# Local attention: score banks and probability tiles regrouped from one per window to one per head of a pair, with the first-tile mask and the value mix adapted

A Trainium2 kernel in raw Bass, reviewed for correctness before it was run.

## The reference

~~~python
import numpy as np
import jax
import jax.numpy as jnp
def _softmax(x, axis=-1):
    return jax.nn.softmax(x, axis=axis)
def _gelu(x):
    return jax.nn.gelu(x, approximate=True)
def _silu(x):
    return jax.nn.silu(x)
def _sigmoid(x):
    return jax.nn.sigmoid(x)
def _layernorm(x, axis=-1, eps=1e-05):
    m = jnp.mean(x, axis=axis, keepdims=True)
    v = jnp.var(x, axis=axis, keepdims=True)
    return (x - m) / jnp.sqrt(v + eps)
def _scatter_add(tgt, idx, src, axis=0):
    return tgt.at[idx].add(src)
def _segment_sum(src, seg, n):
    return jax.ops.segment_sum(src, seg, n)
kernel_name = 'mk_macaron_d1_jaxref_r8_d9ecf7'
def setup_inputs(seed: int=0):
    np.random.seed(seed)
    _w = jnp.asarray
    def _L0_attn_setup():
        import jax, jax.numpy as jnp
        import numpy as np
        D_OUT = 128
        key = jax.random.key(seed)
        k1, k2 = jax.random.split(key)
        x = jax.random.normal(k1, (4, 256, 128), dtype=jnp.float32)
        W_qkv = jax.random.normal(k2, (128, 3 * D_OUT), dtype=jnp.float32) * 0.02
        return {'x': x, 'W_qkv': W_qkv}
    _L0_attn_in = _L0_attn_setup()
    def _L0_ffn_setup():
        import jax, jax.numpy as jnp
        import numpy as np
        DIM = 128
        DEPTH = 2
        HEADS = 8
        DIM_HEAD = 64
        WINDOW = 64
        INNER = HEADS * DIM_HEAD
        HID = int(DIM * 4 * 2 / 3)
        B, N = (2, 1024)
        QK_SCALE = 8.0
        def shift_token(t):
            t1, t2 = jnp.split(t, 2, axis=-1)
            t2 = jnp.pad(t2, ((0, 0), (1, 0), (0, 0)))[:, :-1]
            return jnp.concatenate([t1, t2], axis=-1)
        def l2norm(t):
            return t / jnp.clip(jnp.linalg.norm(t, axis=-1, keepdims=True), 1e-12)
        def rotate_half(x):
            x1, x2 = jnp.split(x, 2, axis=-1)
            return jnp.concatenate([-x2, x1], axis=-1)
        def rotary_xpos(q, k):
            n = q.shape[-2]
            half_idx = jnp.arange(0, DIM_HEAD, 2, dtype=jnp.float32)
            inv_freq = 1.0 / 10000.0 ** (half_idx / DIM_HEAD)
            t = jnp.arange(n, dtype=jnp.float32)
            freqs = t[:, None] * inv_freq[None, :]
            freqs = jnp.concatenate([freqs, freqs], axis=-1)
            base = (half_idx + 0.4 * DIM_HEAD) / (1.4 * DIM_HEAD)
            power = (t - n // 2) / float(WINDOW // 2)
            scale = base[None, :] ** power[:, None]
            scale = jnp.concatenate([scale, scale], axis=-1)
            cos, sin = (jnp.cos(freqs), jnp.sin(freqs))
            q = q * cos * scale + rotate_half(q) * sin * scale
            k = k * cos / scale + rotate_half(k) * sin / scale
            return (q, k)
        def local_attention(q, k, v):
            b, h, n, d = q.shape
            w = n // WINDOW
            bq = q.reshape(b, h, w, WINDOW, d) * QK_SCALE
            bk = k.reshape(b, h, w, WINDOW, d)
            bv = v.reshape(b, h, w, WINDOW, d)
            def look_around(t):
                p = jnp.pad(t, ((0, 0), (0, 0), (1, 0), (0, 0), (0, 0)))
                return jnp.concatenate([p[:, :, :w], p[:, :, 1:]], axis=3)
            bk, bv = (look_around(bk), look_around(bv))
            bt = jnp.arange(n).reshape(w, WINDOW)
            btp = jnp.pad(bt, ((1, 0), (0, 0)), constant_values=-1)
            btk = jnp.concatenate([btp[:w], btp[1:]], axis=1)
            sim = jnp.einsum('bhwid,bhwjd->bhwij', bq, bk)
            i = bt[:, :, None]
            j = btk[:, None, :]
            mask = (i < j) | (i > j + WINDOW) | (j == -1)
            sim = jnp.where(mask, -jnp.finfo(sim.dtype).max, sim)
            attn = jax.nn.softmax(sim, axis=-1)
            out = jnp.einsum('bhwij,bhwjd->bhwid', attn, bv)
            return out.reshape(b, h, n, d)
        def _layer(x, wqkv, qs, ksc, wo, lg, lb, w1, b1, w2, b2):
            b, n, _ = x.shape
            h = shift_token(x)
            qkv = h @ wqkv
            q, k, v = jnp.split(qkv, 3, axis=-1)
            to_heads = lambda t: t.reshape(b, n, HEADS, DIM_HEAD).transpose(0, 2, 1, 3)
            q, k, v = (to_heads(q), to_heads(k), to_heads(v))
            q = l2norm(q) * qs
            k = l2norm(k) * ksc
            q, k = rotary_xpos(q, k)
            o = local_attention(q, k, v)
            o = o.transpose(0, 2, 1, 3).reshape(b, n, INNER)
            x = x + o @ wo
            h = shift_token(x)
            mu = h.mean(-1, keepdims=True)
            var = h.var(-1, keepdims=True)
            h = (h - mu) / jnp.sqrt(var + 1e-05) * lg + lb
            h = h @ w1 + b1
            a, g = jnp.split(h, 2, axis=-1)
            h = a * jax.nn.gelu(g, approximate=False)
            x = x + h @ w2 + b2
            return x
        key = jax.random.key(seed)
        ks = jax.random.split(key, 6)
        return {'x': jax.random.normal(ks[0], (B, N, DIM), jnp.float32), 'wqkv': jax.random.normal(ks[1], (DEPTH, DIM, 3 * INNER), jnp.float32) * 0.02, 'q_scale': jnp.ones((DEPTH, DIM_HEAD), jnp.float32), 'k_scale': jnp.ones((DEPTH, DIM_HEAD), jnp.float32), 'wo': jax.random.normal(ks[2], (DEPTH, INNER, DIM), jnp.float32) * 0.02, 'ln_g': jnp.ones((DEPTH, DIM), jnp.float32), 'ln_b': jnp.zeros((DEPTH, DIM), jnp.float32), 'w1': jax.random.normal(ks[3], (DEPTH, DIM, 2 * HID), jnp.float32) * 0.02, 'b1': jnp.zeros((DEPTH, 2 * HID), jnp.float32), 'w2': jax.random.normal(ks[4], (DEPTH, HID, DIM), jnp.float32) * 0.02, 'b2': jnp.zeros((DEPTH, DIM), jnp.float32)}
    _L0_ffn_in = _L0_ffn_setup()
    _d = {'L0_attn_x': _L0_attn_in['x'], 'L0_attn_W_qkv': _L0_attn_in['W_qkv'], 'L0_ffn_wqkv': _L0_ffn_in['wqkv'], 'L0_ffn_q_scale': _L0_ffn_in['q_scale'], 'L0_ffn_k_scale': _L0_ffn_in['k_scale'], 'L0_ffn_wo': _L0_ffn_in['wo'], 'L0_ffn_ln_g': _L0_ffn_in['ln_g'], 'L0_ffn_ln_b': _L0_ffn_in['ln_b'], 'L0_ffn_w1': _L0_ffn_in['w1'], 'L0_ffn_b1': _L0_ffn_in['b1'], 'L0_ffn_w2': _L0_ffn_in['w2'], 'L0_ffn_b2': _L0_ffn_in['b2']}
    _x0 = _d['L0_attn_x']
    _d['L0_attn_x'] = jax.random.normal(jax.random.fold_in(jax.random.key(seed), 1), (4, 1024, 128), dtype=_x0.dtype)
    del _x0
    return _d
def reference(L0_attn_x, L0_attn_W_qkv, L0_ffn_wqkv, L0_ffn_q_scale, L0_ffn_k_scale, L0_ffn_wo, L0_ffn_ln_g, L0_ffn_ln_b, L0_ffn_w1, L0_ffn_b1, L0_ffn_w2, L0_ffn_b2):
    def _L0_attn_ref(x, W_qkv):
        import jax, jax.numpy as jnp
        import numpy as np
        D_OUT = 128
        B, N, _ = x.shape
        scale = D_OUT ** 0.5
        qkv = jnp.einsum('bnd,de->bne', x, W_qkv)
        q, k, v = jnp.split(qkv, 3, axis=-1)
        scores = jnp.einsum('bnd,bmd->bnm', q, k) / scale
        causal = jnp.triu(jnp.ones((N, N), dtype=bool), k=1)
        scores = jnp.where(causal, -jnp.inf, scores)
        attn = jax.nn.softmax(scores, axis=-1)
        return jnp.einsum('bnm,bmd->bnd', attn, v)
    def _L0_ffn_ref(x, wqkv, q_scale, k_scale, wo, ln_g, ln_b, w1, b1, w2, b2):
        import jax, jax.numpy as jnp
        import numpy as np
        DIM = 128
        DEPTH = 2
        HEADS = 8
        DIM_HEAD = 64
        WINDOW = 64
        INNER = HEADS * DIM_HEAD
        HID = int(DIM * 4 * 2 / 3)
        B, N = (2, 1024)
        QK_SCALE = 8.0
        def shift_token(t):
            t1, t2 = jnp.split(t, 2, axis=-1)
            t2 = jnp.pad(t2, ((0, 0), (1, 0), (0, 0)))[:, :-1]
            return jnp.concatenate([t1, t2], axis=-1)
        def l2norm(t):
            return t / jnp.clip(jnp.linalg.norm(t, axis=-1, keepdims=True), 1e-12)
        def rotate_half(x):
            x1, x2 = jnp.split(x, 2, axis=-1)
            return jnp.concatenate([-x2, x1], axis=-1)
        def rotary_xpos(q, k):
            n = q.shape[-2]
            half_idx = jnp.arange(0, DIM_HEAD, 2, dtype=jnp.float32)
            inv_freq = 1.0 / 10000.0 ** (half_idx / DIM_HEAD)
            t = jnp.arange(n, dtype=jnp.float32)
            freqs = t[:, None] * inv_freq[None, :]
            freqs = jnp.concatenate([freqs, freqs], axis=-1)
            base = (half_idx + 0.4 * DIM_HEAD) / (1.4 * DIM_HEAD)
            power = (t - n // 2) / float(WINDOW // 2)
            scale = base[None, :] ** power[:, None]
            scale = jnp.concatenate([scale, scale], axis=-1)
            cos, sin = (jnp.cos(freqs), jnp.sin(freqs))
            q = q * cos * scale + rotate_half(q) * sin * scale
            k = k * cos / scale + rotate_half(k) * sin / scale
            return (q, k)
        def local_attention(q, k, v):
            b, h, n, d = q.shape
            w = n // WINDOW
            bq = q.reshape(b, h, w, WINDOW, d) * QK_SCALE
            bk = k.reshape(b, h, w, WINDOW, d)
            bv = v.reshape(b, h, w, WINDOW, d)
            def look_around(t):
                p = jnp.pad(t, ((0, 0), (0, 0), (1, 0), (0, 0), (0, 0)))
                return jnp.concatenate([p[:, :, :w], p[:, :, 1:]], axis=3)
            bk, bv = (look_around(bk), look_around(bv))
            bt = jnp.arange(n).reshape(w, WINDOW)
            btp = jnp.pad(bt, ((1, 0), (0, 0)), constant_values=-1)
            btk = jnp.concatenate([btp[:w], btp[1:]], axis=1)
            sim = jnp.einsum('bhwid,bhwjd->bhwij', bq, bk)
            i = bt[:, :, None]
            j = btk[:, None, :]
            mask = (i < j) | (i > j + WINDOW) | (j == -1)
            sim = jnp.where(mask, -jnp.finfo(sim.dtype).max, sim)
            attn = jax.nn.softmax(sim, axis=-1)
            out = jnp.einsum('bhwij,bhwjd->bhwid', attn, bv)
            return out.reshape(b, h, n, d)
        def _layer(x, wqkv, qs, ksc, wo, lg, lb, w1, b1, w2, b2):
            b, n, _ = x.shape
            h = shift_token(x)
            qkv = h @ wqkv
            q, k, v = jnp.split(qkv, 3, axis=-1)
            to_heads = lambda t: t.reshape(b, n, HEADS, DIM_HEAD).transpose(0, 2, 1, 3)
            q, k, v = (to_heads(q), to_heads(k), to_heads(v))
            q = l2norm(q) * qs
            k = l2norm(k) * ksc
            q, k = rotary_xpos(q, k)
            o = local_attention(q, k, v)
            o = o.transpose(0, 2, 1, 3).reshape(b, n, INNER)
            x = x + o @ wo
            h = shift_token(x)
            mu = h.mean(-1, keepdims=True)
            var = h.var(-1, keepdims=True)
            h = (h - mu) / jnp.sqrt(var + 1e-05) * lg + lb
            h = h @ w1 + b1
            a, g = jnp.split(h, 2, axis=-1)
            h = a * jax.nn.gelu(g, approximate=False)
            x = x + h @ w2 + b2
            return x
        for l in range(DEPTH):
            x = _layer(x, wqkv[l], q_scale[l], k_scale[l], wo[l], ln_g[l], ln_b[l], w1[l], b1[l], w2[l], b2[l])
        return x
    x = L0_attn_x
    x = x + 0.5 * _L0_ffn_ref(_layernorm(x, axis=-1), L0_ffn_wqkv, L0_ffn_q_scale, L0_ffn_k_scale, L0_ffn_wo, L0_ffn_ln_g, L0_ffn_ln_b, L0_ffn_w1, L0_ffn_b1, L0_ffn_w2, L0_ffn_b2)
    x = x + _L0_attn_ref(_layernorm(x, axis=-1), L0_attn_W_qkv)
    x = x + 0.5 * _L0_ffn_ref(_layernorm(x, axis=-1), L0_ffn_wqkv, L0_ffn_q_scale, L0_ffn_k_scale, L0_ffn_wo, L0_ffn_ln_g, L0_ffn_ln_b, L0_ffn_w1, L0_ffn_b1, L0_ffn_w2, L0_ffn_b2)
    return x
_drawn_inputs = setup_inputs
def setup_inputs(seed=0):
    import zlib
    import numpy as np
    out = dict(_drawn_inputs(seed))
    spreads = {'L0_ffn_q_scale': (1.0, 0.6),
     'L0_ffn_k_scale': (1.0, 0.6),
     'L0_ffn_ln_g': (1.0, 0.6),
     'L0_ffn_ln_b': (0.0, 0.8),
     'L0_ffn_b1': (0.0, 0.8),
     'L0_ffn_b2': (0.0, 0.1)}
    factors = {'L0_attn_W_qkv': 3.968,
     'L0_ffn_wqkv': 3.344,
     'L0_ffn_wo': 3.315,
     'L0_ffn_w1': 5.291,
     'L0_ffn_w2': 5.211}
    for name, (base, spread) in spreads.items():
        noise = np.random.default_rng([zlib.crc32(name.encode()), seed]).standard_normal(out[name].shape)
        drawn = base * np.exp(spread * noise) if base else spread * noise
        out[name] = jnp.asarray(drawn.astype(out[name].dtype))
    for name, factor in factors.items():
        out[name] = (out[name] * factor).astype(out[name].dtype)
    return out
~~~

## The kernel before

This version passed the check below.

Parts that the change does not touch are left out, as marked.

~~~python
import numpy as np
import concourse.bass as bass
from concourse import mybir
from contextlib import ExitStack
SEQS, N_TOK, D = 4, 1024, 128
P = 128
TILES = N_TOK // P
GROUP = 4
GROUPS = TILES // GROUP
LAYERS = 2
HEADS, HEAD_D, WINDOW = 8, 64, 64
HALF = HEAD_D // 2
INNER = HEADS * HEAD_D
PAIRS = HEADS // 2
HID = int(D * 4 * 2 / 3)
HID_CHUNKS = [(0, 128), (128, 128), (256, HID - 256)]
N_CHUNKS = len(HID_CHUNKS)
B2_ROW = HID - 256
STEPS = 2 * LAYERS * TILES
LN_EPS = 1e-5
NORM2_MIN = 1e-24
MASKED = -1e30
SCORE_SCALE = float(D) ** -0.5
BANKS = 8
PAIR = 2
LOOK = 2
OFFSET = 3
SLOTS = 4
K_SLOTS = 2
W1_COLS = HID + N_CHUNKS * P
SET_UP = 2 + 6 * LAYERS
LOADS = 6
ZEROED = 13
# ... lines 34 to 179 left out
def build(nc, x_in, out, w):
    fp32, fp32r, bf16 = mybir.dt.float32, mybir.dt.float32r, mybir.dt.bfloat16
    ALU, ACT, AX = mybir.AluOpType, mybir.ActivationFunctionType, mybir.AxisListType
    ORDER = stage_order()
# ... lines 184 to 186 left out
    with ctx:
        def sb(name, shape, dt=fp32):
            return ctx.enter_context(nc.sbuf_tensor(name, shape, dt))
        first_sem = []
        def sem(name):
            s = ctx.enter_context(nc.semaphore(name))
# ... lines 193 to 228 left out
        banks = [ctx.enter_context(nc.psum_tensor(f"bank{i}", [P, 512], fp32)) for i in range(BANKS)]
# ... lines 230 to 268 left out
        def read_by(what, s, m):
# ... lines 270 to 294 left out
            }[kind]
        def bank(what, q, m):
            return banks[fill[what, q.s, m] % BANKS]
        def take_bank(pe, what, q, m):
            k = fill[what, q.s, m]
            if k >= BANKS:
                pe.wait_ge(*read_by(*fills[k - BANKS]))
            return banks[k % BANKS]
        def filled(ins, what, q, m):
            ins.then_inc(full[fill[what, q.s, m] % BANKS], 1)
        def wait_full(eng, what, q, m):
# ... lines 306 to 313 left out
        def _(sp):
# ... lines 315 to 322 left out
            with sp.Fori(0, SEQS // PAIR) as it:
                for q in seqs:
                    sp.dma_start(q.x[:, :, :], x_in[bass.ds(PAIR * it + q.s, 1), :, :].rearrange("s (t p) d -> p (s t) d", p=P)).then_inc(q.x_loaded, 16)
                for stage, s, m in ORDER:
                    q = seqs[s]
                    if stage == "project":
                        slot, slot_before = m % SLOTS, (m - 1) % SLOTS
                        sp.wait_ge(q.v_ready, m + 1)
                        if m >= SLOTS:
                            wait_full(sp, "oT", q, m - SLOTS)
                        if m % TILES > 0:
                            sp.dma_start(q.v_even[0:64, slot, :], q.v_odd[64:128, slot_before, :]).then_inc(q.v_shifted[slot], 16)
                        sp.dma_start(q.v_even[64:128, slot, :], q.v_odd[0:64, slot, :]).then_inc(q.v_shifted[slot], 16)
                    if stage == "ff_shift":
                        g = m % GROUPS
# ... lines 338 to 343 left out
                        sp.dma_start(up[1:16, a:a + GROUP, :], src[0:15, a:a + GROUP, :]).then_inc(q.y_shifted, 16)
                        last = min(GROUP, TILES - 1 - a)
                        sp.dma_start(up[0:1, a + 1:a + 1 + last, :], src[127:128, a:a + last, :]).then_inc(q.y_shifted, 16)
                    if stage == "pass_out" and m >= GROUPS:
                        g = m % GROUPS
                        sp.wait_ge(q.x_updated, m + 1)
# ... lines 350 to 358 left out
        def _(pe):
# ... lines 360 to 363 left out
            with pe.Fori(0, SEQS // PAIR) as it:
                for stage, s, m in ORDER:
                    q = seqs[s]
                    t = m % TILES
                    lay = layer_of(m)
                    if stage == "transpose_x":
                        if lay == 0:
                            pe.wait_ge(q.normed_ready, ln_no["input_stats", s, pass_of(m) * GROUPS + t // GROUP] + 1)
                        else:
                            pe.wait_ge(q.ff_added, m // GROUP - GROUPS + 1)
                        b = take_bank(pe, "xT", q, m)
                        filled(pe.transpose(b[:, 0:P], q.y[:, t, :], ident[:, :]), "xT", q, m)
                    if stage == "project":
                        pe.wait_ge(q.hT_hi_ready, 2 * m + 2)
                        pe.wait_ge(q.hT_lo_ready, 2 * m + 2)
                        cols = slice(m % K_SLOTS * P, (m % K_SLOTS + 1) * P)
                        for j, what in enumerate("qkv"):
                            b = take_bank(pe, what, q, m)
                            out_cols = slice(j * INNER, (j + 1) * INNER)
                            pe.matmul(b[:, :], q.hT_hi[:, cols], wqkv_lo[:, lay, out_cols], start=True, stop=False)
                            pe.matmul(b[:, :], q.hT_lo[:, cols], wqkv_hi[:, lay, out_cols], start=False, stop=False)
                            mm = pe.matmul(b[:, :], q.hT_hi[:, cols], wqkv_hi[:, lay, out_cols], start=False, stop=True)
                            filled(mm, what, q, m)
                    if stage == "transpose_qk":
                        pe.wait_ge(q.roped_ready, m + 1)
                        for j, what in enumerate(("qT", "kT")):
                            b = take_bank(pe, what, q, m)
                            for c in range(PAIRS):
                                mm = pe.transpose(b[:, c * P:(c + 1) * P],
                                                  q.roped[:, j * INNER + c * P:j * INNER + (c + 1) * P], ident[:, :])
                            filled(mm, what, q, m)
                    if stage == "scores":
                        pe.wait_ge(q.qT_ready, m + 1)
                        pe.wait_ge(q.kT_ready, m + 1)
                        for win in range(2):
                            b = take_bank(pe, f"s{win}", q, m)
                            mask = first_mask if t == 0 and win == 0 else window_mask
                            pe.matmul(b[:, :].rearrange("p (c k) -> p c k", c=PAIRS), ident16[:, :], mask, start=True, stop=True, skip_group_check=True)
                            k0 = m % K_SLOTS * P + win * WINDOW
                            for c in range(PAIRS):
                                for h in range(2):
                                    r = slice(64 * h, 64 * h + 64)
                                    mm = pe.matmul(b[r, c * P:(c + 1) * P], q.qT[r, c, win * 64:win * 64 + 64],
                                                   q.kT[r, c, k0:k0 + 2 * WINDOW], start=False, stop=True,
                                                   skip_group_check=True)
                            filled(mm, f"s{win}", q, m)
                    if stage == "transpose_probs":
                        for win in range(2):
                            pe.wait_ge(q.probs_ready, 2 * m + win + 1)
                            b = take_bank(pe, f"p{win}", q, m)
                            for c in range(PAIRS):
                                mm = pe.transpose(b[:, c * P:(c + 1) * P], q.probs[:, win * PAIRS + c, :], ident[:, :])
                            filled(mm, f"p{win}", q, m)
                    if stage == "mix_values":
                        b = take_bank(pe, "oT", q, m)
                        for win in range(2):
                            pe.wait_ge(q.pT_ready, 2 * m + win + 1)
                            if win == 0:
                                same = [i for i in range(m + 1) if i % SLOTS == m % SLOTS]
                                pe.wait_ge(q.v_shifted[m % SLOTS], sum(32 if i % TILES else 16 for i in same))
                            v = (q.v_even, q.v_odd)[win]
                            for c in range(PAIRS):
                                for h in range(2):
                                    head = 2 * c + h
                                    mm = pe.matmul(b[64 * h:64 * h + 64, c * P + win * 64:c * P + win * 64 + 64],
                                                   v[:, m % SLOTS, head * 64:head * 64 + 64],
                                                   q.pT[:, win * PAIRS + c, 64 * h:64 * h + 64],
                                                   start=True, stop=True, skip_group_check=True)
                        filled(mm, "oT", q, m)
                    if stage == "attend_out":
                        pe.wait_ge(q.oT_ready, m + 1)
                        b = take_bank(pe, "y", q, m)
                        for c in range(PAIRS):
                            mm = pe.matmul(b[:, 0:D], q.oT[:, c, :], wo[:, lay, c, :],
                                           start=(c == 0), stop=(c == PAIRS - 1))
                        filled(mm, "y", q, m)
                    if stage in ("ff_up", "ff_down"):
                        lay = m // GROUPS % LAYERS
                    if stage == "ff_transpose":
                        pe.wait_ge(q.normed_ready, ln_no["ff_stats", s, m] + 1)
                        b = take_bank(pe, "ffT", q, m)
                        for i in range(GROUP):
                            mm = pe.transpose(b[:, i * P:(i + 1) * P], normed[:, i, :], ident[:, :])
                        filled(mm, "ffT", q, m)
                    if stage == "ff_up":
                        pe.wait_ge(nT_ready, through_no["ff_norm", s, m] + 1)
                        pe.wait_ge(nT_lo_ready, ff_no[s, m] + 1)
                        for c, (at, size) in enumerate(HID_CHUNKS):
                            for what, base in ((f"gate{c}", HID), (f"lin{c}", 0)):
                                b = take_bank(pe, what, q, m)
                                cols = slice(base + at, base + at + P)
                                pe.matmul(b[:, :], w1_lo[:, lay, cols], nT_hi[:, :], start=True, stop=False)
                                pe.matmul(b[:, :], w1_hi[:, lay, cols], nT_lo[:, :], start=False, stop=False)
                                mm = pe.matmul(b[:, :], w1_hi[:, lay, cols], nT_hi[:, :], start=False, stop=True)
                                filled(mm, what, q, m)
                    if stage == "ff_down":
                        pe.wait_ge(hid_ready, N_CHUNKS * (ff_no[s, m] + 1))
                        b = take_bank(pe, "ff", q, m)
                        for i in range(GROUP):
                            for c, (at, size) in enumerate(HID_CHUNKS):
                                rows = size + 1 if c == N_CHUNKS - 1 else size
                                mm = pe.matmul(b[:, i * P:(i + 1) * P], hid[0:rows, c, i * P:(i + 1) * P],
                                               w2[0:rows, lay, c, :], start=(c == 0), stop=(c == N_CHUNKS - 1))
                        filled(mm, "ff", q, m)
                    if stage == "global_transpose":
                        pe.wait_ge(q.normed_ready, ln_no["global_stats", s, m] + 1)
                        b = take_bank(pe, "GxT", q, m)
                        for i in range(GROUP):
                            mm = pe.transpose(b[:, i * P:(i + 1) * P], normed[:, i, :], ident[:, :])
                        filled(mm, "GxT", q, m)
                    if stage == "global_project":
                        pe.wait_ge(nT_ready, through_no["global_norm", s, m] + 1)
                        for j, what in enumerate(("Gq", "Gk")):
                            b = take_bank(pe, what, q, m)
                            filled(pe.matmul(b[:, :], gw[:, j * D:(j + 1) * D], nT[:, :], start=True, stop=True), what, q, m)
                        b = take_bank(pe, "Gv", q, m)
                        for i in range(GROUP):
                            mm = pe.matmul(b[:, i * P:(i + 1) * P], nT[:, i * P:(i + 1) * P], gw[:, 2 * D:3 * D],
                                           start=True, stop=True)
                        filled(mm, "Gv", q, m)
                    if stage == "global_scores":
                        pe.wait_ge(q.gqkv_ready, 3 * (m // GROUP + 1))
# ... lines 486 to 502 left out
                    if stage == "global_mix":
                        b = take_bank(pe, "Go", q, m)
                        for j in range(m + 1):
                            if j % GROUP == 0:
                                pe.wait_ge(q.gpT_ready, g_unit[m, j // GROUP])
                            mm = pe.matmul(b[:, 0:D], q.g_pT[m % 2][:, j, :], q.g_v[:, j, :], start=(j == 0), stop=(j == m))
                        filled(mm, "Go", q, m)
                end_sequence(pe, it)
        @block.scalar
        def _(act):
# ... lines 513 to 524 left out
            with act.Fori(0, SEQS // PAIR) as it:
                for stage, s, m in ORDER:
                    q = seqs[s]
                    t = m % TILES
                    lay = layer_of(m)
                    if stage == "transpose_x":
                        b = wait_full(act, "xT", q, m)
                        at = m % K_SLOTS * P
                        act.activation(q.hT_hi[0:64, at:at + P], b[0:64, 0:P], ACT.Copy).then_inc(q.hT_hi_ready, 1)
                        ins = act.activation(q.hT_hi[64:128, at + 1:at + P + 1], b[64:128, 0:P], ACT.Copy)
                        if m % K_SLOTS == K_SLOTS - 1:
                            before = b[64:128, P - 1:P] if t < TILES - 1 else zero_col[64:128, :]
                            ins = act.activation(q.hT_hi[64:128, 0:1], before, ACT.Copy)
                        ins.then_inc(q.hT_hi_ready, 1)
                    if stage == "project":
                        if m:
                            act.wait_ge(q.norm2_ready, m)
                        for j, what in enumerate("qk"):
                            b = wait_full(act, what, q, m)
                            ins = act.activation(q.squares[:, j * INNER:(j + 1) * INNER], b[:, :], ACT.Square)
                            ins.then_inc(q.squares_ready, 1)
                        b = wait_full(act, "v", q, m)
                        ins = act.activation(q.v_odd[:, m % SLOTS, :], b[:, :], ACT.Copy)
                        ins.then_inc(q.v_ready, 1)
                    if stage == "transpose_qk":
                        b = wait_full(act, "qT", q, m)
                        ins = act.activation(q.qT[:, :, :], b[:, :].rearrange("p (c q) -> p c q", c=PAIRS), ACT.Copy)
                        ins.then_inc(q.qT_ready, 1)
                        b = wait_full(act, "kT", q, m)
                        kT_new = b[:, :].rearrange("p (c k) -> p c k", c=PAIRS)
                        at = WINDOW + m % K_SLOTS * P
                        ins = act.activation(q.kT[:, :, at:at + P], kT_new, ACT.Copy)
                        if m % K_SLOTS == K_SLOTS - 1:
                            ins = act.activation(q.kT[:, :, 0:WINDOW], kT_new[:, :, WINDOW:P], ACT.Copy)
                        ins.then_inc(q.kT_ready, 1)
                    if stage == "scores":
                        for win in range(2):
                            act.wait_ge(q.max_ready, 2 * m + win + 1)
                            b = bank(f"s{win}", q, m)
                            for c in range(PAIRS):
                                i = win * PAIRS + c
                                ins = act.activation(q.probs[:, i, :], b[:, c * P:(c + 1) * P], ACT.Exp,
                                                     bias=q.neg_max[:, i:i + 1], scale=1.0,
                                                     accum_out=q.row_sum[:, i:i + 1])
                            ins.then_inc(q.exp_ready, 1)
                    if stage == "transpose_probs":
                        for win in range(2):
                            b = wait_full(act, f"p{win}", q, m)
                            act.activation(q.pT[:, win * PAIRS:(win + 1) * PAIRS, :].rearrange("p c r -> p (c r)"), b[:, :],
                                           ACT.Copy).then_inc(q.pT_ready, 1)
                    if stage in ("ff_transpose", "ff_up"):
                        lay = m // GROUPS % LAYERS
                    if stage == "ff_transpose":
                        b = wait_full(act, "ffT", q, m)
                        act.activation(nT_hi[:, :], b[:, :], ACT.Identity, bias=ln_b[:, lay:lay + 1], scale=ln_g[:, lay:lay + 1])
                        ins = act.activation(nT[:, :], b[:, :], ACT.Identity, bias=ln_b[:, lay:lay + 1], scale=ln_g[:, lay:lay + 1])
                        ins.then_inc(nT_ready, 1)
                    if stage == "ff_up":
                        for c, (at, size) in enumerate(HID_CHUNKS):
                            b = wait_full(act, f"gate{c}", q, m)
                            k = N_CHUNKS * ff_no[s, m] + c
                            if k >= 2:
                                act.wait_ge(hid_ready, k - 1)
                            ins = act.activation(gate[0:size, k % 2, :], b[0:size, :], ACT.Gelu, bias=b1[0:size, lay, 1, c:c + 1])
                            ins.then_inc(gate_ready, 1)
                    if stage == "global_transpose":
                        b = wait_full(act, "GxT", q, m)
# ... lines 592 to 600 left out
                    if stage == "global_scores":
                        act.wait_ge(q.gmax_ready, m + 1)
                        for c in range(m // GROUP + 1):
                            b = bank(f"Gs{c}", q, m)
                            keys = min((c + 1) * 512, (m + 1) * P) - c * 512
                            ins = act.activation(q.g_probs[m % 2][:, c * GROUP:c * GROUP + keys // P, :].rearrange("p a b -> p (a b)"),
# ... lines 607 to 611 left out
        def _(dve):
            dve.wait_ge(masks_loaded, 32)
            dve.tensor_copy(ident16[:, :], ident[:, :]).then_inc(set_up, 1)
            dve.tensor_copy(mask16[:, :], mask_f[:, :]).then_inc(set_up, 1)
            def split_rest(lo, raw, hi, step):
# ... lines 617 to 620 left out
            for lay in range(LAYERS):
                for raw, table, j in ((cos_raw, cos_t, 0), (sin_raw, sin_t, 1)):
                    for i in range(2):
                        gain = qk_gain[:, lay, j, i, :].unsqueeze(1).to_broadcast([P, TILES, HEAD_D])
                        dve.tensor_tensor(table[:, lay, :, i, :], raw[:, :, i, :], gain, ALU.mult).then_inc(set_up, 1)
            split_rest(wqkv_lo[:, 1, :], wqkv_raw[1], wqkv_hi[:, 1, :], 2)
# ... lines 627 to 645 left out
            with dve.Fori(0, SEQS // PAIR) as it:
                for stage, s, m in ORDER:
                    q = seqs[s]
                    t = m % TILES
                    lay = layer_of(m)
                    a = m % GROUPS * GROUP
# ... lines 652 to 659 left out
                    if stage == "transpose_x":
                        b = bank("xT", q, m)
                        at = m % K_SLOTS * P
                        dve.wait_ge(q.hT_hi_ready, 2 * m + 2)
                        dve.tensor_tensor(q.hT_lo[0:64, at:at + P], b[0:64, 0:P], q.hT_hi[0:64, at:at + P].bitcast(fp32),
                                          ALU.subtract).then_inc(q.hT_lo_ready, 1)
                        if m % K_SLOTS == K_SLOTS - 1:
                            before = b[64:128, P - 1:P] if t < TILES - 1 else zero_col[64:128, :]
                            dve.tensor_tensor(q.hT_lo[64:128, 0:1], before, q.hT_hi[64:128, 0:1].bitcast(fp32), ALU.subtract)
                        ins = dve.tensor_tensor(q.hT_lo[64:128, at + 1:at + P + 1], b[64:128, 0:P],
                                                q.hT_hi[64:128, at + 1:at + P + 1].bitcast(fp32), ALU.subtract)
                        ins.then_inc(q.hT_lo_ready, 1)
                    if stage == "project":
                        if m:
                            dve.wait_ge(q.roped_ready, m)
                        for j, what in enumerate("qk"):
                            dve.wait_ge(q.squares_ready, 2 * m + j + 1)
                            b = bank(what, q, m)
                            a_out = q.rope_a[:, j * INNER:(j + 1) * INNER]
                            b_out = q.rope_b[:, j * INNER:(j + 1) * INNER]
                            cos = cos_t[:, lay, t, j, :].unsqueeze(1).to_broadcast([P, HEADS, HEAD_D])
                            dve.tensor_tensor(a_out.rearrange("p (h d) -> p h d", h=HEADS),
                                              b[:, :].rearrange("p (h d) -> p h d", h=HEADS), cos, ALU.mult).then_inc(q.products_ready, 1)
                            for half in range(2):
                                o, i = half * HALF, (1 - half) * HALF
                                sin = sin_t[:, lay, t, j, o:o + HALF].unsqueeze(1).to_broadcast([P, HEADS, HALF])
                                ins = dve.tensor_tensor(b_out.rearrange("p (h d) -> p h d", h=HEADS)[:, :, o:o + HALF],
                                                        b[:, :].rearrange("p (h d) -> p h d", h=HEADS)[:, :, i:i + HALF],
                                                        sin, ALU.mult)
                                ins.then_inc(q.products_ready, 1)
                    if stage == "norm_sums":
                        dve.tensor_reduce(q.norm2[:, :], q.squares[:, :].rearrange("p (h d) -> p h d", d=HEAD_D),
                                          AX.X, ALU.add).then_inc(q.norm2_ready, 1)
                    if stage == "rope_finish":
                        dve.wait_ge(q.rope_sum_ready, m + 1)
                        dve.wait_ge(q.inv_norm_ready, m + 1)
                        if m:
                            wait_full(dve, "kT", q, m - 1)
                        inv = q.inv_norm[:, :].unsqueeze(2).to_broadcast([P, 2 * HEADS, HEAD_D])
                        dve.tensor_tensor(q.roped[:, :].rearrange("p (h d) -> p h d", d=HEAD_D),
                                          q.rope_a[:, :].rearrange("p (h d) -> p h d", d=HEAD_D), inv,
                                          ALU.mult).then_inc(q.roped_ready, 1)
                    if stage == "scores":
                        for win in range(2):
                            b = wait_full(dve, f"s{win}", q, m)
                            dve.tensor_reduce(q.neg_max[:, win * PAIRS:(win + 1) * PAIRS],
                                              b[:, :].rearrange("p (c k) -> p c k", c=PAIRS), AX.X, ALU.max,
                                              negate=True).then_inc(q.max_ready, 1)
                    if stage == "probs_finish":
                        for win in range(2):
                            dve.wait_ge(q.exp_ready, 2 * m + win + 1)
                            dve.reciprocal(q.inv_sum[:, win * PAIRS:(win + 1) * PAIRS],
                                           q.row_sum[:, win * PAIRS:(win + 1) * PAIRS]).then_inc(q.inv_sum_ready, 1)
                    if stage == "mix_values":
                        b = wait_full(dve, "oT", q, m)
                        ins = dve.tensor_copy(q.oT[:, :, :], b[:, :].rearrange("p (c q) -> p c q", c=PAIRS))
                        ins.then_inc(q.oT_ready, 1)
                    if stage == "attend_out":
                        b = wait_full(dve, "y", q, m)
                        ins = dve.tensor_tensor(q.y[:, t, :], b[:, 0:D], q.y[:, t, :], ALU.add)
                        ins.then_inc(q.attended, 1)
                    if stage == "ff_stats":
                        dve.wait_ge(q.y_shifted, 4 * 16 * (m + 1))
                        token_stats(q, ln_no[stage, s, m], q.shifted[:, a:a + GROUP, :])
                    if stage in ("ff_norm", "global_norm"):
                        if through_no[stage, s, m]:
                            dve.wait_ge(nT_ready, through_no[stage, s, m])
                    if stage == "ff_norm":
                        normalise(q, ln_no["ff_stats", s, m], q.shifted[:, a:a + GROUP, :], normed[:, :, :])
                    if stage == "ff_transpose":
                        dve.wait_ge(nT_ready, through_no["ff_norm", s, m] + 1)
                        dve.tensor_tensor(nT_lo[:, :], nT[:, :], nT_hi[:, :].bitcast(fp32), ALU.subtract).then_inc(nT_lo_ready, 1)
                    if stage == "ff_up":
                        lay = m // GROUPS % LAYERS
                        for c, (at, size) in enumerate(HID_CHUNKS):
                            b = wait_full(dve, f"lin{c}", q, m)
                            k = N_CHUNKS * ff_no[s, m] + c
# ... lines 737 to 746 left out
                    if stage == "pass_out":
                        g = m % GROUPS
                        i = m // GROUPS
                        dve.wait_ge(q.ff_added, (i * LAYERS + LAYERS - 1) * GROUPS + g + 1)
                        rows = slice(g * GROUP, (g + 1) * GROUP)
                        dve.scalar_tensor_tensor(q.x[:, rows, :].rearrange("p t d -> p (t d)"),
                                                 q.y[:, rows, :].rearrange("p t d -> p (t d)"), 0.5,
# ... lines 754 to 760 left out
                    if stage == "global_scores":
# ... lines 762 to 766 left out
                        if m < GROUP:
                            ins = dve.tensor_scalar(q.g_negmax[:, m % 2:m % 2 + 1], q.g_max[:, m % 2, 0:1], -SCORE_SCALE, None, ALU.mult)
                        else:
                            ins = dve.tensor_scalar(q.g_negmax[:, m % 2:m % 2 + 1], q.g_max[:, m % 2, 0:1],
                                                    q.g_max[:, m % 2, 1:2], -SCORE_SCALE, ALU.max, ALU.mult)
                        ins.then_inc(q.gmax_ready, 1)
                    if stage == "global_probs":
# ... lines 774 to 785 left out
                        if m >= 2:
                            dve.wait_ge(q.g_added, m - 1)
                        dve.reciprocal(q.g_inv[:, m % 2:m % 2 + 1], total).then_inc(q.ginv_ready, 1)
                    if stage == "global_mix":
                        b = wait_full(dve, "Go", q, m)
# ... lines 791 to 796 left out
        def _(pool):
            parts = [(hid[64:128, N_CHUNKS - 1, :], 1.0),
                     (minus_half[:, :], -0.5), (zero_col[:, :], 0.0)]
            for q in seqs:
                parts += [(q.hT_hi[64:128, 0:1].bitcast(fp32), 0.0),
                          (q.hT_lo[64:128, 0:1].bitcast(fp32), 0.0),
                          (q.kT[:, :, 0:WINDOW], 0.0),
                          (q.shifted[0:1, 0, 64:128], 0.0)]
            parts += [(q.v_even[0:64, 0, :], 0.0) for q in seqs]
            assert len(parts) == ZEROED
            for i, (part, value) in enumerate(parts):
                if i == ZEROED - PAIR:
                    pool.wait_ge(set_up, SET_UP)
                if i:
                    pool.wait_ge(zeroed, i)
                pool.memset(part, value).then_inc(zeroed, 1)
            pool.wait_ge(zeroed, ZEROED)
            with pool.Fori(0, SEQS // PAIR) as it:
                for stage, s, m in ORDER:
                    q = seqs[s]
                    if stage == "project":
                        pool.wait_ge(q.products_ready, 6 * (m + 1))
                        pool.tensor_tensor(q.rope_a[:, :], q.rope_a[:, :], q.rope_b[:, :], ALU.add).then_inc(q.rope_sum_ready, 1)
                    if stage == "norm_sums":
                        pool.wait_ge(q.norm2_ready, m + 1)
                        if m:
                            pool.wait_ge(q.roped_ready, m)
                        pool.tensor_scalar(q.inv_norm[:, :], q.norm2[:, :], NORM2_MIN, None, ALU.max).then_inc(q.norm2_clipped, 1)
                        pool.wait_ge(q.norm2_clipped, m + 1)
                        pool.tensor_tensor(q.inv_norm[:, :], q.inv_norm[:, :], minus_half[:, :], ALU.pow).then_inc(q.inv_norm_ready, 1)
                    if stage == "probs_finish":
                        for win in range(2):
                            pool.wait_ge(q.inv_sum_ready, 2 * m + win + 1)
                            p = q.probs[:, win * PAIRS:(win + 1) * PAIRS, :]
                            inv = q.inv_sum[:, win * PAIRS:(win + 1) * PAIRS].unsqueeze(2).to_broadcast([P, PAIRS, P])
                            pool.tensor_tensor(p, p, inv, ALU.mult).then_inc(q.probs_ready, 1)
                    if (stage, s, m) in ln_no:
                        u = ln_no[stage, s, m]
                        pool.wait_ge(q.mean_var_ready, GROUP * (u + 1))
                        pool.tensor_scalar(q.var_eps[:, u % 2, :], q.mean_var[:, u % 2, :, 1], LN_EPS, None, ALU.add).then_inc(q.eps_added, 1)
                        pool.wait_ge(q.eps_added, u + 1)
                        if u >= 2:
                            pool.wait_ge(q.normed_ready, u - 1)
                        pool.tensor_tensor(q.rstd[:, u % 2, :], q.var_eps[:, u % 2, :], minus_half[:, 0:GROUP], ALU.pow).then_inc(q.rstd_ready, 1)
                end_sequence(pool, it)
def kernel(L0_attn_x, L0_attn_W_qkv, L0_ffn_wqkv, L0_ffn_q_scale, L0_ffn_k_scale, L0_ffn_wo, L0_ffn_ln_g,
           L0_ffn_ln_b, L0_ffn_w1, L0_ffn_b1, L0_ffn_w2, L0_ffn_b2):
    import concourse.bacc as bacc
    from concourse.bass_utils import run_bass_kernel_spmd
    f = np.float32
    half_idx = np.arange(0, HEAD_D, 2, dtype=f)
    inv_freq = (f(1.0) / f(10000.0) ** (half_idx / f(HEAD_D))).astype(f)
    pos = np.arange(N_TOK, dtype=f)
    angle = pos[:, None] * inv_freq[None, :]
    base = ((half_idx + f(0.4 * HEAD_D)) / f(1.4 * HEAD_D)).astype(f)
    xpos = base[None, :] ** ((pos - N_TOK // 2) / f(WINDOW // 2))[:, None]
    angle, xpos = (np.concatenate([a, a], axis=1) for a in (angle, xpos))
    sign = np.where(np.arange(HEAD_D) < HALF, f(-1), f(1))
    qk_scale = f(8.0)
    cos = np.stack([qk_scale * np.cos(angle) * xpos, np.cos(angle) / xpos], axis=1)
    sin = np.stack([qk_scale * np.sin(angle) * xpos * sign, np.sin(angle) / xpos * sign], axis=1)
    cos, sin = (np.ascontiguousarray(a.reshape(TILES, P, 2, HEAD_D).transpose(1, 0, 2, 3).astype(f)) for a in (cos, sin))
    i, j = np.arange(P)[:, None] % WINDOW, np.arange(P)[None, :]
    inside = (j >= i) & (j <= i + WINDOW)
    window = np.where(inside, f(0), f(MASKED))
    first = np.where(inside & (j >= WINDOW), f(0), f(MASKED))
    causal = np.where(j <= np.arange(P)[:, None], f(0), f(MASKED))
    masks = np.concatenate([window, first, causal], axis=1).astype(f)
    def swap(a):
        return np.concatenate([a[:, HALF:], a[:, :HALF]], axis=1)
    qs, ks = np.asarray(L0_ffn_q_scale), np.asarray(L0_ffn_k_scale)
    gain = np.stack([np.stack([qs, ks], axis=1), np.stack([swap(qs), swap(ks)], axis=1)], axis=1)
    b1 = np.asarray(L0_ffn_b1)
    w1_cols = np.zeros((P, LAYERS, W1_COLS), f)
    w1_cols[:, :, :2 * HID] = np.asarray(L0_ffn_w1).transpose(1, 0, 2)
    b1_cols = np.zeros((P, LAYERS, 2, N_CHUNKS), f)
    w2 = np.asarray(L0_ffn_w2)
    w2_rows = np.zeros((P, LAYERS, N_CHUNKS, D), f)
    for c, (at, size) in enumerate(HID_CHUNKS):
        for part in range(2):
            b1_cols[:size, :, part, c] = b1[:, part * HID + at:part * HID + at + size].T
        w2_rows[:size, :, c, :] = w2[:, at:at + size, :].transpose(1, 0, 2)
    w2_rows[B2_ROW, :, N_CHUNKS - 1, :] = np.asarray(L0_ffn_b2)
    arrays = {
        "x": np.asarray(L0_attn_x),
        "wqkv": np.asarray(L0_ffn_wqkv).transpose(1, 0, 2),
        "wo": np.asarray(L0_ffn_wo).reshape(LAYERS, PAIRS, P, D).transpose(2, 0, 1, 3),
        "w1": w1_cols,
        "w2": w2_rows, "b1": b1_cols,
        "ln_g": np.asarray(L0_ffn_ln_g).T, "ln_b": np.asarray(L0_ffn_ln_b).T,
        "gw": np.asarray(L0_attn_W_qkv),
        "qk_gain": np.broadcast_to(gain[None], (P,) + gain.shape),
        "ident": np.eye(P, dtype=f), "masks": masks, "cos": cos, "sin": sin,
    }
    arrays = {k: np.ascontiguousarray(a) for k, a in arrays.items()}
    nc = bacc.Bacc("TRN2", target_bir_lowering=False, num_devices=1)
    aps = {k: nc.dram_tensor(f"in_{k}", a.shape, mybir.dt.float32, kind="ExternalInput").ap() for k, a in arrays.items()}
    out = nc.dram_tensor("out_x", (SEQS, N_TOK, D), mybir.dt.float32, kind="ExternalOutput").ap()
# ... lines 895 to 898 left out
~~~

## The change

The change regroups local attention so that each score bank holds one head of every pair, with the tile's two windows on its two partition halves. Successive score matmuls then use the four 64x64 corners of the PE array, and each bank gets the score matmuls of only one row half. The mask for a sequence's first tile now covers both windows in one 128-row pattern. The softmax, the transposes and the value mix follow the new layout with the same semaphore counts.

~~~diff
--- before.py
+++ after.py
@@ -394,41 +394,43 @@
                             filled(mm, what, q, m)
                     if stage == "scores":
                         pe.wait_ge(q.qT_ready, m + 1)
                         pe.wait_ge(q.kT_ready, m + 1)
-                        for win in range(2):
-                            b = take_bank(pe, f"s{win}", q, m)
-                            mask = first_mask if t == 0 and win == 0 else window_mask
-                            pe.matmul(b[:, :].rearrange("p (c k) -> p c k", c=PAIRS), ident16[:, :], mask, start=True, stop=True, skip_group_check=True)
-                            k0 = m % K_SLOTS * P + win * WINDOW
-                            for c in range(PAIRS):
+                        b = [take_bank(pe, f"s{h}", q, m) for h in range(2)]
+                        for h in range(2):
+                            pe.matmul(b[h][:, :].rearrange("p (c k) -> p c k", c=PAIRS), ident16[:, :],
+                                      first_mask if t == 0 else window_mask, start=True, stop=True, skip_group_check=True)
+                        for c in range(PAIRS):
+                            for win in range(2):
+                                k0 = m % K_SLOTS * P + win * WINDOW
+                                out_rows = slice(64 * win, 64 * win + 64)
+                                mm = []
                                 for h in range(2):
                                     r = slice(64 * h, 64 * h + 64)
-                                    mm = pe.matmul(b[r, c * P:(c + 1) * P], q.qT[r, c, win * 64:win * 64 + 64],
-                                                   q.kT[r, c, k0:k0 + 2 * WINDOW], start=False, stop=True,
-                                                   skip_group_check=True)
-                            filled(mm, f"s{win}", q, m)
+                                    mm.append(pe.matmul(b[h][out_rows, c * P:(c + 1) * P], q.qT[r, c, win * 64:win * 64 + 64],
+                                                        q.kT[r, c, k0:k0 + 2 * WINDOW], start=False, stop=True,
+                                                        skip_group_check=True))
+                        for h in range(2):
+                            filled(mm[h], f"s{h}", q, m)
                     if stage == "transpose_probs":
-                        for win in range(2):
-                            pe.wait_ge(q.probs_ready, 2 * m + win + 1)
-                            b = take_bank(pe, f"p{win}", q, m)
+                        for h in range(2):
+                            pe.wait_ge(q.probs_ready, 2 * m + h + 1)
+                            b = take_bank(pe, f"p{h}", q, m)
                             for c in range(PAIRS):
-                                mm = pe.transpose(b[:, c * P:(c + 1) * P], q.probs[:, win * PAIRS + c, :], ident[:, :])
-                            filled(mm, f"p{win}", q, m)
+                                mm = pe.transpose(b[:, c * P:(c + 1) * P], q.probs[:, h * PAIRS + c, :], ident[:, :])
+                            filled(mm, f"p{h}", q, m)
                     if stage == "mix_values":
                         b = take_bank(pe, "oT", q, m)
-                        for win in range(2):
-                            pe.wait_ge(q.pT_ready, 2 * m + win + 1)
-                            if win == 0:
-                                same = [i for i in range(m + 1) if i % SLOTS == m % SLOTS]
-                                pe.wait_ge(q.v_shifted[m % SLOTS], sum(32 if i % TILES else 16 for i in same))
-                            v = (q.v_even, q.v_odd)[win]
+                        pe.wait_ge(q.pT_ready, 2 * m + 2)
+                        same = [i for i in range(m + 1) if i % SLOTS == m % SLOTS]
+                        pe.wait_ge(q.v_shifted[m % SLOTS], sum(32 if i % TILES else 16 for i in same))
+                        for win, v in enumerate((q.v_even, q.v_odd)):
                             for c in range(PAIRS):
                                 for h in range(2):
                                     head = 2 * c + h
                                     mm = pe.matmul(b[64 * h:64 * h + 64, c * P + win * 64:c * P + win * 64 + 64],
                                                    v[:, m % SLOTS, head * 64:head * 64 + 64],
-                                                   q.pT[:, win * PAIRS + c, 64 * h:64 * h + 64],
+                                                   q.pT[:, h * PAIRS + c, 64 * win:64 * win + 64],
                                                    start=True, stop=True, skip_group_check=True)
                         filled(mm, "oT", q, m)
                     if stage == "attend_out":
                         pe.wait_ge(q.oT_ready, m + 1)
@@ -557,21 +559,21 @@
                         if m % K_SLOTS == K_SLOTS - 1:
                             ins = act.activation(q.kT[:, :, 0:WINDOW], kT_new[:, :, WINDOW:P], ACT.Copy)
                         ins.then_inc(q.kT_ready, 1)
                     if stage == "scores":
-                        for win in range(2):
-                            act.wait_ge(q.max_ready, 2 * m + win + 1)
-                            b = bank(f"s{win}", q, m)
+                        for h in range(2):
+                            act.wait_ge(q.max_ready, 2 * m + h + 1)
+                            b = bank(f"s{h}", q, m)
                             for c in range(PAIRS):
-                                i = win * PAIRS + c
+                                i = h * PAIRS + c
                                 ins = act.activation(q.probs[:, i, :], b[:, c * P:(c + 1) * P], ACT.Exp,
                                                      bias=q.neg_max[:, i:i + 1], scale=1.0,
                                                      accum_out=q.row_sum[:, i:i + 1])
                             ins.then_inc(q.exp_ready, 1)
                     if stage == "transpose_probs":
-                        for win in range(2):
-                            b = wait_full(act, f"p{win}", q, m)
-                            act.activation(q.pT[:, win * PAIRS:(win + 1) * PAIRS, :].rearrange("p c r -> p (c r)"), b[:, :],
+                        for h in range(2):
+                            b = wait_full(act, f"p{h}", q, m)
+                            act.activation(q.pT[:, h * PAIRS:(h + 1) * PAIRS, :].rearrange("p c r -> p (c r)"), b[:, :],
                                            ACT.Copy).then_inc(q.pT_ready, 1)
                     if stage in ("ff_transpose", "ff_up"):
                         lay = m // GROUPS % LAYERS
                     if stage == "ff_transpose":
@@ -699,18 +701,18 @@
                         dve.tensor_tensor(q.roped[:, :].rearrange("p (h d) -> p h d", d=HEAD_D),
                                           q.rope_a[:, :].rearrange("p (h d) -> p h d", d=HEAD_D), inv,
                                           ALU.mult).then_inc(q.roped_ready, 1)
                     if stage == "scores":
-                        for win in range(2):
-                            b = wait_full(dve, f"s{win}", q, m)
-                            dve.tensor_reduce(q.neg_max[:, win * PAIRS:(win + 1) * PAIRS],
+                        for h in range(2):
+                            b = wait_full(dve, f"s{h}", q, m)
+                            dve.tensor_reduce(q.neg_max[:, h * PAIRS:(h + 1) * PAIRS],
                                               b[:, :].rearrange("p (c k) -> p c k", c=PAIRS), AX.X, ALU.max,
                                               negate=True).then_inc(q.max_ready, 1)
                     if stage == "probs_finish":
-                        for win in range(2):
-                            dve.wait_ge(q.exp_ready, 2 * m + win + 1)
-                            dve.reciprocal(q.inv_sum[:, win * PAIRS:(win + 1) * PAIRS],
-                                           q.row_sum[:, win * PAIRS:(win + 1) * PAIRS]).then_inc(q.inv_sum_ready, 1)
+                        for h in range(2):
+                            dve.wait_ge(q.exp_ready, 2 * m + h + 1)
+                            dve.reciprocal(q.inv_sum[:, h * PAIRS:(h + 1) * PAIRS],
+                                           q.row_sum[:, h * PAIRS:(h + 1) * PAIRS]).then_inc(q.inv_sum_ready, 1)
                     if stage == "mix_values":
                         b = wait_full(dve, "oT", q, m)
                         ins = dve.tensor_copy(q.oT[:, :, :], b[:, :].rearrange("p (c q) -> p c q", c=PAIRS))
                         ins.then_inc(q.oT_ready, 1)
@@ -824,12 +826,12 @@
                         pool.tensor_scalar(q.inv_norm[:, :], q.norm2[:, :], NORM2_MIN, None, ALU.max).then_inc(q.norm2_clipped, 1)
                         pool.wait_ge(q.norm2_clipped, m + 1)
                         pool.tensor_tensor(q.inv_norm[:, :], q.inv_norm[:, :], minus_half[:, :], ALU.pow).then_inc(q.inv_norm_ready, 1)
                     if stage == "probs_finish":
-                        for win in range(2):
-                            pool.wait_ge(q.inv_sum_ready, 2 * m + win + 1)
-                            p = q.probs[:, win * PAIRS:(win + 1) * PAIRS, :]
-                            inv = q.inv_sum[:, win * PAIRS:(win + 1) * PAIRS].unsqueeze(2).to_broadcast([P, PAIRS, P])
+                        for h in range(2):
+                            pool.wait_ge(q.inv_sum_ready, 2 * m + h + 1)
+                            p = q.probs[:, h * PAIRS:(h + 1) * PAIRS, :]
+                            inv = q.inv_sum[:, h * PAIRS:(h + 1) * PAIRS].unsqueeze(2).to_broadcast([P, PAIRS, P])
                             pool.tensor_tensor(p, p, inv, ALU.mult).then_inc(q.probs_ready, 1)
                     if (stage, s, m) in ln_no:
                         u = ln_no[stage, s, m]
                         pool.wait_ge(q.mean_var_ready, GROUP * (u + 1))
@@ -858,9 +860,10 @@
     cos, sin = (np.ascontiguousarray(a.reshape(TILES, P, 2, HEAD_D).transpose(1, 0, 2, 3).astype(f)) for a in (cos, sin))
     i, j = np.arange(P)[:, None] % WINDOW, np.arange(P)[None, :]
     inside = (j >= i) & (j <= i + WINDOW)
     window = np.where(inside, f(0), f(MASKED))
-    first = np.where(inside & (j >= WINDOW), f(0), f(MASKED))
+    first_window = (np.arange(P)[:, None] < WINDOW) & (j < WINDOW)
+    first = np.where(inside & ~first_window, f(0), f(MASKED))
     causal = np.where(j <= np.arange(P)[:, None], f(0), f(MASKED))
     masks = np.concatenate([window, first, causal], axis=1).astype(f)
     def swap(a):
         return np.concatenate([a[:, HALF:], a[:, :HALF]], axis=1)
~~~

## The check

The check is the build for the chip, then a run in the instruction-level simulator with its race detector on. The run must end, and the outputs must be finite and agree with the reference within bounds. The ways it can end:

A. it passes
B. a data race: two accesses to the same memory (SBUF, PSUM or DRAM) that nothing orders, a PSUM bank conflict among them
C. a semaphore race: a wait that different increments can meet, or an increment or clear that is not ordered with a wait and can change what the wait sees
D. deadlock or hang: instructions wait on each other for ever, whether the build finds the cycle, the simulator stops, or the run times out
E. NaN or inf turns up in an output or on the way
F. wrong values: finite, but they differ from the reference by more than the check allows
G. a read of memory that was never written or still holds another tile's data, or an access out of bounds
H. the build refuses the kernel: no space, an operand or instruction that the hardware rules do not allow, or a check of the builder such as low-precision accumulation
I. the chip stops the program with an error

## The review, before the run

**Layout, traced end to end.**
- The score output is `b[h][out_rows, c*P:(c+1)*P]` with `out_rows = 64*win`. Row 64·win+i is query i of window `win`, and the column block is pair c.
- `neg_max`, `probs` and `row_sum` are indexed by `h * PAIRS + c` on DVE, ACT and Pool alike.
- The transpose gives `pT[key, h*PAIRS+c, 64*win+i]`. The mix reads `q.pT[:, h * PAIRS + c, 64 * win:64 * win + 64]` against head 2c+h of `v_even` or `v_odd`.
- The mix writes rows 64h and columns c·128+64·win, as before, so `oT` is unchanged.

**Masks.**
- `i` is taken modulo 64, so `window` already serves both row halves.
- `first` must drop keys j<64 only for rows below 64. `inside & ~first_window` does this, and rows 64..127 keep the normal band.
- No row is fully masked: row i<64 keeps j from 64 to 64+i.
- Both heads use `first_mask` at t==0, which is right because each bank now contains window 0.
- Stale `kT` columns 0..63 and stale `v_even` rows at t==0 are finite. They get probability zero, as before.

**PSUM accumulation.** Each bank gets a full `start=True` mask matmul before any `start=False` score matmul. The two banks are distinct, so neither mask clears the other's bits. Each [64,128] block is accumulated once.

**Row tiles in one bank.** This is the riskiest hardware point. The Trainium skill's PSUM page says that writes from different row tiles of one tiling mode into one bank and quadrant collide. Here operand rows 64h of the score matmuls always go to `b[h]`: of these matmuls, s0 sees only row tile 0 and s1 only row tile 64. The tiles (0,0), (64,0), (0,64) and (64,64) are issued in sequence without sharing a bank between row halves. The new tile positions (0,64) and (64,0) start on legal multiples.

**Completion signal.** `mm` is rebuilt per (c, win). After the loops it holds the c=3, win=1 matmuls of both heads, the last write to each bank. The skill's TensorE page states that matmuls complete in program order, so `filled(mm[h], ...)` covers all eight score matmuls and the mask of bank h. `then_inc` on `mm[0]` comes after `mm[1]` is emitted. It is attached to the instruction object and updates a different `full` semaphore. This late attachment deserves the least trust, but nothing shown forbids it.

**Bank reuse and deadlock.** Both `take_bank` calls now precede the work, still in order s0, s1, matching the fill numbers by name. The s1 fill is k0+1, so its wait concerns fill k0−7, which belongs to an earlier stage. A reader that needed the present s0 would sit after the adjacent s0/s1 handling on DVE or ACT. It would then need s1 too and would have hung the old version. There is no new cycle.

**Counts.** Per tile there are still two increments each of `max_ready`, `exp_ready`, `inv_sum_ready`, `probs_ready` and `pT_ready`. Waits are 2m+h+1, and the mix waits for 2m+2. Both probability transposes precede the mix on PE, so that stronger wait is met. It is also needed, since each window now reads both head halves. `v_shifted` keeps its old sum, ahead of the first value matmul.

**Reuse in flight.**
- ACT overwrites a `pT` half only after `wait_full` on p{h}, whose transposes follow the previous mix in PE order.
- `probs`, `row_sum`, `neg_max` and `inv_sum` halves are contiguous blocks of four units, with the same chain exp → reciprocal → multiply → transpose → next scores.
- `qT` and `kT` reads end before the next `transpose_qk` on PE, as before.
- DVE may read s0 while `mm[1]` finishes in s1, which is another bank.

**Numerics.** The products, the mask magnitude and the softmax are the same, only relocated.

Chances: A 90%, B 3%, C 1%, D 1%, E 0.5%, F 2%, G 0.5%, H 1.5%, I 0.5%.

Forecast: A

## The result

The version passed the check.

## Which parts matter

Each of these was run through the same check:

- the change without its part at lines 398 to 424 (from `for win in range(2):`) of the kernel before: failed with a data race ("RaceCondition: Single-core race (core 0) / READ(pT0) without proper synchronization with prior op WRITE(pT0) which is Activation instruction #41, but this READ is only synchronized with Activation instructions through #40. / Prior Instruction I-7256 : ACT Activation wait:S[full3]>=3 out=[dt.float32@pT0_set+512:[[1024, 128], [1, 512]]] in=[dt.float32@bank3_set:[[512, 128], [1, 512]], 0, 1, 0] func=ActivationFunctionType.Copy  update:S[pT_ready0]++1")
- the change without its part at lines 561 to 573 (from `for win in range(2):`) of the kernel before: passed the check
- the change without its part at lines 709 to 712 (from `for win in range(2):`) of the kernel before: passed the check

## Why

**The wait before the value mix, settled by a run.** Each window's matmuls in `mix_values` read `q.pT[:, h * PAIRS + c, 64 * win:64 * win + 64]` for both values of h, so window 0 already needs both halves of `pT`. ACT writes those halves with two separate activations, each adding one to `pT_ready`. The new `pe.wait_ge(q.pT_ready, 2 * m + 2)` covers both.

The run that kept the old lines 398 to 424 restored the old score grouping and the old per-window wait `2 * m + win + 1`, but it kept the new `pT` index, which lies just after that part. With win = 0 and h = 1 it read units 4 to 7 after waiting for only one of the two activations.

The tool named this pair: the write is to `pT0_set+512`, and 512 is PAIRS·P, the start of the second half. The read was "only synchronized with Activation instructions through #40", one short of the writer #41. That mix also paired window-grouped scores with a head-grouped read. The race was reported first, so the values of that mixture were never judged.

**Renames.** The parts at 561 to 573 (ACT) and 709 to 712 (DVE) only rename the loop variable. `f"s{win}"` and `f"s{h}"` give the same bank names, and the offsets are the same. Leaving either part out passed.

**Completion of two banks filled together.** The c, win, h loops alternate between `b[0]` and `b[1]`. `mm` is reset for each (c, win), so at the end it holds the last write to each bank, and `filled(mm[h], ...)` signals on those. Signalling on a list kept from the first trip would let DVE's `tensor_reduce` start early (not run). The increment is attached to `mm[0]` after `mm[1]` is built. The passing run shows that the builder accepts this.

**Row tiles and banks.** In one `scores` stage operand rows 64h write only to `b[h]`, so the score matmuls of the two row tiles use different banks. Sending both heads to one bank at `out_rows` would put different row tiles on the same bank and quadrant, which the Trainium skill's PSUM page lists as a collision (not run).

**Accumulation.** The full-bank mask matmul with `start=True` comes before every `start=False` score matmul in that bank. Each [64,128] block receives exactly one addition.

**First-tile mask.** One mask now serves both windows of a tile. `first_window` is true only for rows below 64 and keys below 64, so rows of window 0 keep keys 64 to 64+i. Rows of window 1 keep their whole band, including keys from window 0.

The old `first`, with `j >= WINDOW` on all rows, would have removed those keys from window 1. Choosing `first_mask` only for h = 0 would have let head 1 attend to the padding. Both would be wrong values; neither was run.

**Bank order.** Both `take_bank` calls now come before any score matmul. The run ended, so this earlier claim of s1 forms no cycle here.

**Not settled.** No run isolates the mask edit, the late signal, the bank assignment or the early claim of s1. Those explanations rest on the code and on the full version passing. No timing was shown, so any gain in speed is open.

## On a chip

As said above, different row tiles writing one bank and quadrant at the same time collide, with wrong sums or an error. The code keeps the score matmuls of each row tile in their own bank, but nothing shown says whether the simulator models that collision, and no run on a chip is shown.

## The review in hindsight

The review forecast A, and that was right. The deciding step was "It is also needed, since each window now reads both head halves", said of the wait for 2m+2. The run without the part at 398 to 424 confirmed it, with a race on the second half of `pT`.

The mask was worked row by row and the row-to-bank mapping was checked against the collision rule, so two other ways to break this regrouping were checked in the code.

"This late attachment deserves the least trust" named a point that the full version passed with and that no run isolates. The only ordering that a run showed to be fragile was the `pT_ready` wait, which the review treated under counts.

## What to carry to other kernels

When a regrouping changes which axis a producer's halves stand for, recount for every consumer how many of those increments each of its reads now needs. A wait that was exact for the old grouping can be one short even though the totals stay the same. When the matmul read index changes, check the wait before it again: here the new index with the old wait was a data race. When regrouping row-tiled matmuls, also check that different row tiles do not write the same PSUM bank and quadrant at the same time.
